# A change to a kernel

A Trainium2 kernel in Tile for eight cores. Each change is traced through the code before it is run; then its result is given, and at the end why.

## The inputs

From the reference program:

~~~python
kernel_name = 'mk_prb_d1_jaxref_r8_2837e1'
~~~

The reference program's inputs, by name, type and shape, before any split over the cores:

~~~text
L0_attn_hidden_states: bfloat16 [8, 512, 128]
L0_attn_Wq: bfloat16 [128, 128]
L0_attn_bq: bfloat16 [128]
L0_attn_Wk: bfloat16 [128, 128]
L0_attn_bk: bfloat16 [128]
L0_attn_Wv: bfloat16 [128, 128]
L0_attn_bv: bfloat16 [128]
L0_attn_Wo: bfloat16 [128, 128]
L0_attn_bo: bfloat16 [128]
L0_attn_Wpk: bfloat16 [128, 128]
L0_attn_bpk: bfloat16 [128]
L0_attn_Wpq: bfloat16 [128, 128]
L0_attn_bpq: bfloat16 [128]
L0_attn_rel_emb: bfloat16 [64, 128]
L0_attn_ln_g: bfloat16 [128]
L0_attn_ln_b: bfloat16 [128]
L0_ffn_router_w: bfloat16 [8, 128]
L0_ffn_w1_w: bfloat16 [8, 512, 128]
L0_ffn_w1_b: bfloat16 [8, 512]
L0_ffn_w2_w: bfloat16 [8, 128, 512]
L0_ffn_w2_b: bfloat16 [8, 128]
L0_ffn_wg_w: bfloat16 [8, 512, 128]
L0_ffn_wg_b: bfloat16 [8, 512]
~~~

## The kernel

This version passes the check below. Parts that the changes do not touch are left out, as marked.

~~~python
import ml_dtypes
import numpy as np
import concourse.bass as bass
from concourse import mybir
BF = mybir.dt.bfloat16
F32 = mybir.dt.float32
ACTF = mybir.ActivationFunctionType
ALU = mybir.AluOpType
AX = mybir.AxisListType
NH, HD, S, H = 16, 8, 512, 128
E, F = 8, 512
SCALE = float(1.0 / np.sqrt(np.float32(24.0)))
BUCKET_POS = [32, 33, 34, 35, 36, 37, 38, 39, 40, 41, 42, 43, 44, 45, 46, 47, 48, 49, 50, 50, 51, 51, 52, 52, 53, 53,
              54, 54, 55, 55, 55, 56, 56, 56, 57, 57, 57, 58, 58, 58, 59, 59, 59, 59, 60, 60, 60, 60, 61, 61, 61, 61,
              61, 62, 62, 62, 62, 62]
BUCKET_NEG = [32, 31, 30, 29, 28, 27, 26, 25, 24, 23, 22, 21, 20, 19, 18, 17, 16, 15, 14, 14, 13, 13, 12, 12, 11, 11,
              10, 10, 9, 9, 9, 8, 8, 8, 7, 7, 7, 6, 6, 6, 5, 5, 5, 5, 4, 4, 4, 4, 3, 3, 3, 3, 3, 2, 2, 2, 2, 2, 1, 1,
              1, 1, 1, 1]
def bucket(delta):
    if delta >= 0:
        return BUCKET_POS[delta] if delta < len(BUCKET_POS) else 63
    return BUCKET_NEG[-delta] if -delta < len(BUCKET_NEG) else 0
UZ = 383
UY = 191
WZ = 368
WY = 176
GROUPS = [(0, 0), (0, 1), (1, 0), (1, 1)]
# ... lines 28 to 88 left out
    for gi, (t, par) in enumerate(GROUPS):
# ... lines 90 to 104 left out
    for par in range(2):
# ... lines 106 to 108 left out
def input_shard_spec():
    return {"L0_attn_hidden_states": (("core_a", "core_b", "hbm"), None, None)}
def ppos(c, q):
    if c == 0:
        return q + 64
    if c == 1:
        return q if q < 64 else (q + 704 if q < 320 else q + 256)
    if c == 2:
        return q + 1792 if q < 192 else (q + 1344 if q < 448 else q + 2048)
    return q + 1984
PIECES = [(0, 0, 512), (1, 0, 64), (1, 64, 320), (1, 320, 512), (2, 0, 192), (2, 192, 448), (2, 448, 512),
          (3, 0, 512)]
def kernel(tc, ins, outs):
# ... lines 122 to 127 left out
    with tc.sbuf_pool(name="sb", bufs=1) as sb, \
# ... lines 129 to 134 left out
            tc.tile_pool(name="dr", bufs=1, space=bass.MemoryType.DRAM) as dr, \
            tc.manual_schedule():
        def T(shape, dt, name):
            return sb.tile(shape, dt, name=name, tag=name)
        def unit():
            return pu.tile([128, 2, 512], F32, name="unit", tag="unit")
        def bank(dt=F32, n=512):
            return pu.tile([128, 2 * n], dt, name="unit", tag="unit")[:, 0:n]
        rel = T([64, 128], BF, "rel")
        xt = T([128, 4, 128], BF, "xt")
# ... lines 145 to 148 left out
        W = {n: T([128, 128], BF, n) for n in ["Wq", "Wk", "Wpk", "Wpq", "Wv", "Wo"]}
# ... lines 150 to 173 left out
        def load_expert(e):
            for n in ("wg", "w1"):
                wT[n, e] = wp.tile([128, 1, 512], BF, name=n, tag=n)
                nc.sync.dma_start_transpose(wT[n, e][:], g["ffn_%s_w" % n][e])
            wT["w2", e] = wp.tile([128, 4, 128], BF, name="w2", tag="w2")
            nc.sync.dma_start_transpose(wT["w2", e][:], g["ffn_w2_w"][e])
        def C(n, rows_=128):
            o, w = off[n]
            return cb[0:rows_, o:o + w]
# ... lines 183 to 210 left out
        V1 = T([128, 4, 16, 32], BF, "V1")
        nc.gpsimd.memset(V1[:], 1.0)
        NBK = 4
        BKs = [T([128, 32 * 32 + 16], BF, "BK%d" % i) for i in range(NBK)]
        for b in BKs:
            nc.gpsimd.memset(b[:], 0.0)
        load_expert(0)
        nc.sync.dma_start(out=cb[:, n1:], in_=cb_d[:, n1:])
        load_expert(1)
        Wp = {}
        for n in ("Wk", "Wq"):
            Wp[n] = T([128, 128], BF, n + "p")
            nc.scalar.copy(Wp[n][:].rearrange("c (d h) -> c h d", d=8), W[n][:].rearrange("c (h d) -> c h d", d=8))
        re0 = T([64, 128], F32, "re0")
        nc.vector.tensor_scalar(re0[:], rel[:], rmv[:, 0:1], rrs[:, 0:1], op0=ALU.subtract, op1=ALU.mult)
        nc.vector.tensor_tensor(out=re0[:], in0=re0[:], in1=lng[:], op=ALU.mult)
        reb = T([64, 128], BF, "reb")
        nc.vector.tensor_tensor(out=reb[:], in0=re0[:], in1=lnb[:], op=ALU.add)
        xn = T([128, 4, 128], BF, "xn")
        for c in range(4):
            nc.vector.tensor_scalar(xn[:, c, :], xt[:, c, :], mv[:, c, 0:1], rs[:, c:c + 1],
                                    op0=ALU.subtract, op1=ALU.mult)
        pT2 = bank(BF, 1024)
        for c in range(4):
            nc.tensor.transpose(pT2[:, 128 * c:128 * c + 128], xt[:, c, :], C("ident"))
        nc.tensor.transpose(pT2[:, 512:520], rwn[:], C("ident", 8)[:, 0:8])
        nc.tensor.transpose(pT2[:, 520:552], bn_[:, 0, :], C("ident", 32)[:, 0:32])
        nc.tensor.transpose(pT2[:, 552:584], bn_[:, 1, :], C("ident", 32)[:, 0:32])
        pT = bank(BF, 1024)
        for c in range(4):
            nc.tensor.transpose(pT[:, 128 * c:128 * c + 128], xn[:, c, :], C("ident"))
# ... lines 242 to 245 left out
        xTr = T([128, 584], BF, "xTr")
        nc.scalar.copy(xTr[:], pT2[:, 0:584])
        nc.vector.tensor_copy(xnN[:].rearrange("q (p c) -> q p c", c=4),
                              pT[:, 0:512].rearrange("q (c p) -> q p c", c=4))
# ... lines 250 to 256 left out
        gtb = T([128, 4, 8], BF, "gtb")
        pl = bank()
        for c in range(4):
            nc.tensor.matmul(pl[:, 8 * c:8 * c + 8], lhsT=xTr[:, 128 * c:128 * c + 128], rhs=rwT, start=True, stop=True)
# ... lines 261 to 263 left out
        mrs = T([128, 4], F32, "mrs")
        nc.vector.tensor_tensor(out=mrs[:], in0=mv[:, :, 0], in1=rs[:], op=ALU.mult)
        lg2 = T([128, 2, 4, 8], F32, "lg2")
        nc.vector.tensor_tensor(out=lg2[:, 0], in0=lg[:, 0:4, :], in1=rs[:, :, None].to_broadcast([128, 4, 8]),
                                op=ALU.mult)
        nc.vector.tensor_tensor(out=lg2[:, 1], in0=lg[:, 4:5, :].to_broadcast([128, 4, 8]),
                                in1=mrs[:, :, None].to_broadcast([128, 4, 8]), op=ALU.mult)
        nc.vector.tensor_tensor(out=lgt[:], in0=lg2[:, 0], in1=lg2[:, 1], op=ALU.subtract)
        for c in range(4):
            nc.vector.max(mx[:, c, :], lgt[:, c, :])
        nc.vector.tensor_tensor(out=ex[:], in0=lgt[:], in1=mx[:, :, 0:1].to_broadcast([128, 4, 8]), op=ALU.subtract)
        nc.scalar.activation(ex[:], ex[:], ACTF.Exp)
        def gates():
            sm = T([128, 4], F32, "sm")
            nc.vector.reduce_sum(sm[:], ex[:], axis=AX.X)
            nc.vector.reciprocal(sm[:], sm[:])
            mk = T([128, 4, 8], F32, "mk")
            nc.vector.tensor_tensor(out=mk[:], in0=lgt[:], in1=mx[:, :, 1:2].to_broadcast([128, 4, 8]), op=ALU.is_ge)
            nc.vector.tensor_tensor(out=gt[:], in0=ex[:], in1=mk[:], op=ALU.mult)
            nc.vector.tensor_tensor(out=gt[:], in0=gt[:], in1=sm[:, :, None].to_broadcast([128, 4, 8]), op=ALU.mult)
            nc.vector.tensor_copy(gtb[:], gt[:])
        pE = T([128, UZ + UY], BF, "pE")
        pkE = pE[:, 0:UZ]
        pqE = pE[:, UZ:UZ + UY]
        p_d = dr.tile([128, UZ + UY], BF, name="p_d", tag="p_d")
# ... lines 289 to 291 left out
        def pos1():
            pr = bank(BF, 1024)
            nc.tensor.transpose(pr[:, 0:64], reb[:], C("ident", 64)[:, 0:64])
            nc.scalar.copy(reT[:], pr[:, 0:64])
        def pos2():
            ppo = bank()
            for i, n in enumerate(["Wpk", "Wpq"]):
                o = ppo[0:64, 128 * i:128 * i + 128]
                nc.tensor.matmul(o, lhsT=reT[:], rhs=W[n][:], start=True, stop=False)
                nc.tensor.matmul(o, lhsT=ones[:, 0:64], rhs=rows[:, i, :], start=False, stop=True)
            nc.scalar.copy(pos[:].rearrange("p (i d h) -> p i h d", i=2, d=8),
                           ppo[0:64, 0:256].rearrange("p (i h d) -> p i h d", i=2, d=8))
        def pos3():
            pe = unit()
            nc.tensor.matmul(pe[:, 0, 0:UZ], lhsT=pos[:, 0:128], rhs=C("oh1", 64), start=True, stop=True)
            nc.tensor.matmul(pe[:, 1, 0:UY], lhsT=pos[:, 128:256], rhs=C("oh2", 64), start=True, stop=True)
            nc.scalar.copy(pkE, pe[:, 0, 0:UZ])
            nc.scalar.copy(pqE, pe[:, 1, 0:UY])
            nc.sync.dma_start(out=p_d[:, :], in_=pE[:])
            nc.vector.tensor_copy(pcol[:, 0:1], pqE[:, UY - 1:UY])
            nc.vector.tensor_copy(pcol[:, 1:2], pqE[:, 0:1])
        colf = T([128, 4], F32, "colf")
        kp = T([128, 512], BF, "kp")
        qp = T([128, 512], BF, "qp")
        q_d = dr.tile([16, 128, 32], BF, name="q_d", tag="q_d")
        k_d = dr.tile([16, 128, 32], BF, name="k_d", tag="k_d")
        BQc = T([128, 16, 32], BF, "BQc")
        BKc = T([128, 16, 32], BF, "BKc")
        def kq1():
            pcl = bank()
            nc.tensor.matmul(pcl[:, 0:2], lhsT=C("perm"), rhs=cols[:, 0:2], start=True, stop=True)
            nc.scalar.copy(colf[:, 0:2], pcl[:, 0:2])
            pqk = unit()
            nc.tensor.matmul(pqk[:, 1, :], lhsT=Wp["Wk"][:], rhs=xnP, start=True, stop=True)
            nc.tensor.matmul(pqk[:, 0, :], lhsT=Wp["Wq"][:], rhs=xnP, start=True, stop=True)
            nc.scalar.activation(kp[:], pqk[:, 1, :], ACTF.Identity, bias=colf[:, 1:2])
            nc.scalar.activation(qp[:], pqk[:, 0, :], ACTF.Identity, bias=colf[:, 0:1])
            for d, a in ((k_d, kp), (q_d, qp)):
                nc.sync.dma_start(out=bass.AP(d[:, :, :].tensor, 15 * 4096, [[32, 128], [-4096, 16], [1, 32]]),
                                  in_=a[:].rearrange("p (r a) -> p r a", r=16))
        def fetch_qk():
            for dst, d in ((BKc, k_d), (BQc, q_d)):
                nc.sync.dma_start(out=dst[:].rearrange("p h a -> p (h a)"),
                                  in_=d[:, :, :].rearrange("r (d h) a -> (r d) (h a)", d=8))
        Z, ZZ = {}, {}
        def fetch(gi, j, eng):
            t, par = GROUPS[gi]
            h = 8 * t + par + 2 * j
            z = zp.tile([128, UZ + WY], BF, name="Z", tag="Z")
            eng.dma_start(out=z[:], in_=bass.AP(p_d[:, :].tensor, h * (UZ + UY),
                                                [[1, 16], [16 * (UZ + UY), 8], [1, UZ + WY]]))
            Z[gi, j] = z
            ZZ[gi, j] = z[:, UZ:UZ + WY]
        QB, QM, KA = {}, {}, {}
        qn = qp[:].rearrange("p (r a) -> p a r", r=16)
        kn = kp[:].rearrange("p (r a) -> p a r", r=16)
        KB, EX, EV = {}, {}, {}
        def prepA(t):
            pc = bank()
            for rot in range(2):
                s = C("S%d" % t)[:, 256 * rot:256 * rot + 128]
                nc.tensor.matmul(pc[:, 2 * rot:2 * rot + 1], lhsT=s, rhs=pkE[:, 0:1], start=True, stop=True)
                nc.tensor.matmul(pc[:, 2 * rot + 1:2 * rot + 2], lhsT=s, rhs=pkE[:, UZ - 1:UZ], start=True, stop=True)
            KB[t] = T([128, 4], F32, "kb%d" % t)
            nc.scalar.copy(KB[t][:], pc[:, 0:4])
        def prepX(t):
            e_ = T([128, 512], BF, "ex%d" % t)
            nc.vector.scalar_tensor_tensor(out=e_[:], in0=C("A%d" % t), scalar=pcol[:, 0:1], in1=C("S%d" % t),
                                           op0=ALU.mult, op1=ALU.add)
            nc.vector.scalar_tensor_tensor(out=e_[:, 0:384], in0=C("B%d" % t), scalar=pcol[:, 1:2],
                                           in1=e_[:, 0:384], op0=ALU.mult, op1=ALU.add)
            for i, v in enumerate(("up", "mid0", "mid1", "low")):
                EX[t, v] = e_[:, 128 * i:128 * i + 128]
        def prepB(t):
            ku = unit()
            nc.tensor.matmul(ku[:, 0, :], lhsT=C("S%d" % t)[:, 0:128], rhs=qn, start=True, stop=True)
            nc.tensor.matmul(ku[:, 1, :], lhsT=C("S%d" % t)[:, 384:512], rhs=qn, start=True, stop=True)
            for rot in range(2):
                qb = T([128, 640], BF, "QB%d%d" % (t, rot))
                nc.gpsimd.memset(qb[:, 0:64], 0.0)
                nc.gpsimd.memset(qb[:, 576:640], 0.0)
                nc.scalar.activation(qb[:, 64:576], ku[:, rot, :], ACTF.Identity, bias=cf[:, 2:3])
                QB[t, rot] = qb
                qm = T([128, 4, 128], BF, "QM%d%d" % (t, rot))
                nc.gpsimd.tensor_tensor(
                    out=qm[:], in0=qb[:, 128 * rot:128 * rot + 512].rearrange("p (c x) -> p c x", c=4),
                    in1=C("ind")[:, None, 128 * rot:128 * rot + 128].to_broadcast([128, 4, 128]), op=ALU.add)
                QM[t, rot] = qm
        def prepC(t):
            kl = unit()
            nc.tensor.matmul(kl[:, 0, :], lhsT=EX[t, "low"], rhs=kn, start=True, stop=True)
            nc.tensor.matmul(kl[:, 1, :], lhsT=EX[t, "up"], rhs=kn, start=True, stop=True)
            for i, v in enumerate(("low", "up")):
                EV[t, v] = T([128, 512], BF, "ka%s%d" % (v, t))
                b = KB[t][:, 2:3] if v == "low" else KB[t][:, 1:2]
                nc.scalar.activation(EV[t, v][:], kl[:, i, :], ACTF.Identity, bias=b)
        def prepD(t):
            km = unit()
            nc.tensor.matmul(km[:, 0, :], lhsT=EX[t, "mid0"], rhs=kn, start=True, stop=True)
            nc.tensor.matmul(km[:, 1, :], lhsT=EX[t, "mid1"], rhs=kn, start=True, stop=True)
            for rot in range(2):
                e_ = T([128, 512], BF, "kam%d%d" % (t, rot))
                nc.vector.tensor_tensor(out=e_[:].rearrange("p (c k) -> p c k", c=4),
                                        in0=km[:, rot, :].rearrange("p (c k) -> p c k", c=4),
                                        in1=C("mmid")[:, None, :].to_broadcast([128, 4, 128]), op=ALU.mult)
                EV[t, "mid%d" % rot] = e_
        def prepE(t, par):
            for v in ("low", "up", "mid0", "mid1"):
                kk = T([128, 512], BF, "KA%s%d%d" % (v, t, par))
                nc.gpsimd.tensor_scalar(kk[:], EV[t, v][:], cf[:, par:par + 1], 1.0, op0=ALU.mult, op1=ALU.mult)
                KA[v, t, par] = kk
        def values():
            pv_ = bank()
            for c in range(4):
                nc.tensor.matmul(pv_[:, 128 * c:128 * c + 128], lhsT=xnN[:, 128 * c:128 * c + 128],
                                 rhs=W["Wv"][:], start=True, stop=True)
            nc.scalar.copy(V1[:, :, :, 0:8], pv_[:].rearrange("p (c h d) -> p c h d", c=4, h=16))
        def far(gi, js):
            t, par = GROUPS[gi]
            us = [unit() for j in js]
            ops = {}
            for un, j in zip(us, js):
                def mm(o, c, v, rot, q0, q1, start, j=j):
                    b = (32 * j + 32 * rot) % 128
                    nc.tensor.matmul(o, lhsT=KA[v, t, par][b:b + 32, 128 * c:128 * c + 128],
                                     rhs=QB[t, rot][b:b + 32, 64 + q0:64 + q1], start=start, stop=True,
                                     skip_group_check=True, tile_position=(b, 0))
                ops[j] = [lambda mm=mm, un=un: mm(un[:, 0, 0:320], 0, "low", 1, 192, 512, True),
                          lambda mm=mm, un=un: mm(un[:, 1, 192:512], 3, "up", 0, 0, 320, True),
                          lambda mm=mm, un=un: mm(un[:, 0, 320:512], 1, "low", 1, 320, 512, False),
                          lambda mm=mm, un=un: mm(un[:, 1, 0:192], 2, "up", 0, 0, 192, False)]
            for i in range(4):
                for j in js:
                    ops[j][i]()
            Ps = []
            for un in us:
                P = pp.tile([128, 2560], BF, name="P", tag="P")
                p = P[:]
                nc.scalar.activation(bass.AP(p.tensor, p.offset + 256, [list(p.ap[0]), [1536, 2], [1, 512]]), un[:],
                                     ACTF.Exp, scale=SCALE)
                Ps.append(P)
            return Ps
        def expand(gi, j, n):
            hh = 8 * GROUPS[gi][0] + GROUPS[gi][1] + 2 * j
            BQ = wk.tile([128, 16, 32], BF, name="BQ", tag="BQ")
            nc.vector.tensor_tensor(out=BQ[:], in0=BQc[:, hh, None, :].to_broadcast([128, 16, 32]),
                                    in1=C("dmask")[:, :, None].to_broadcast([128, 16, 32]), op=ALU.mult)
            BK = BKs[n % NBK]
            nc.gpsimd.tensor_tensor(out=BK[:, 0:1024].rearrange("p (a x) -> p a x", a=32)[:, :, 16:32],
                                    in0=BKc[:, hh, :, None].to_broadcast([128, 32, 16]),
                                    in1=C("dmask")[:, None, :].to_broadcast([128, 32, 16]), op=ALU.mult)
            return BQ, BK
        def mid_base(gi, j, un):
            t, par = GROUPS[gi]
            g0 = 32 * j
            g1 = (32 * j + 32) % 128
            def mm(o, c, v, rot, rhs, start):
                b = g1 if rot else g0
                nc.tensor.matmul(o, lhsT=KA[v, t, par][b:b + 32, 128 * c:128 * c + 128], rhs=rhs, start=start,
                                 stop=False, skip_group_check=True, tile_position=(b, 0))
            qa = QM[t, 0][g0:g0 + 32]
            qb = QM[t, 1][g1:g1 + 32]
            ba = QB[t, 0][g0:g0 + 32]
            bb = QB[t, 1][g1:g1 + 32]
            ops = [lambda: mm(un[:, 0, 0:64], 1, "up", 0, ba[:, 64:128], True),
                   lambda: mm(un[:, 1, 448:512], 2, "low", 1, bb[:, 64 + 448:64 + 512], True),
                   lambda: mm(un[:, 0, 64:128], 0, "mid0", 0, qa[:, 0, 64:128], False),
                   lambda: mm(un[:, 1, 384:448], 3, "mid1", 1, qb[:, 3, 0:64], False)]
            for c in range(3):
                ops += [lambda c=c: mm(un[:, 0, 128 * c + 128:128 * c + 256], c + 1, "mid0", 0, qa[:, c + 1, :], False),
                        lambda c=c: mm(un[:, 1, 128 * c:128 * c + 128], c, "mid1", 1, qb[:, c, :], False)]
            return ops
        def mid_c2p(gi, j, BQ, un):
            for o in range(-64, 192, 16):
                c0 = 1 if o < 0 else 0
                c1 = 3 if o >= 128 else 4
                b, col = (0, o + 64) if o < 64 else (1, o - 64)
                ov = un[:, b, :].rearrange("p (c x) -> p c x", c=4)[:, c0:c1, col:col + 16]
                a0 = 8 * c0 + o // 16
                n = c1 - c0
                rhs = BQ[:, :, a0:a0 + 8 * (n - 1) + 1:8].rearrange("p r c -> p c r")
                nc.tensor.matmul(ov, lhsT=Z[gi, j][:, 176 - o:176 - o + 128], rhs=rhs, start=False, stop=False,
                                 skip_group_check=True)
        def mid_p2c(gi, j, BK, un):
            for c in range(4):
                for i in range(2):
                    for s in range(4):
# ... lines 479 to 482 left out
                        for b, x0, x1 in ((0, lo, min(hi, 64)), (1, max(lo, 64), hi)):
# ... lines 484 to 487 left out
                            nc.tensor.matmul(un[32 * s:32 * s + 32, b, col:col + x1 - x0], lhsT=BK[:, a:a + 32],
                                             rhs=ZZ[gi, j][:, y:y + x1 - x0], start=False, stop=(i == 1),
                                             skip_group_check=True, tile_position=(0, 32 * s))
        def mid(gi, js, exp_ops, Ps):
            us = [unit() for j in js]
            o2 = [mid_base(gi, j, un) for j, un in zip(js, us)]
            for i in range(len(o2[0])):
                for o in o2:
                    o[i]()
            for j, un, (BQ, BK) in zip(js, us, exp_ops):
                mid_c2p(gi, j, BQ, un)
            for j, un, (BQ, BK), P in zip(js, us, exp_ops, Ps):
                mid_p2c(gi, j, BK, un)
                p = P[:]
                nc.scalar.activation(bass.AP(p.tensor, p.offset, [list(p.ap[0]), [128, 2], [768, 4], [1, 128]]),
                                     un[:].rearrange("p b (c x) -> p b c x", c=4), ACTF.Exp, scale=SCALE)
        ctxT = {}
        pvu = {}
        def pv(gi, Pd, part):
            t, par = GROUPS[gi]
            if part == 0:
                pvu[gi] = unit()
            pvb = pvu[gi][:, 0, :]
            zb = pvu[gi][:, 1, :]
            if part < 2:
                for c, q0, q1 in PIECES[4 * part:4 * part + 4]:
                    for j in range(4):
                        h = 8 * t + par + 2 * j
                        a = ppos(c, q0)
                        nc.tensor.matmul(pvb[32 * j:32 * j + 32, q0:q1], lhsT=V1[:, c, h, :],
                                         rhs=Pd[j][:, a:a + q1 - q0], start=(c == 0), stop=(c == 3),
                                         skip_group_check=True, tile_position=(0, 32 * j))
            if part == 1:
                cz = w2p.tile([128, 512], BF, name="cz", tag="cz")
                nc.vector.tensor_copy(cz[:], pvb)
                pvu[gi, "cz"] = cz
            if part == 2:
                nc.tensor.matmul(zb, lhsT=C("selz"), rhs=pvu[gi, "cz"][:], start=True, stop=True)
                rz = w2p.tile([128, 512], F32, name="rz", tag="rz")
                nc.vector.reciprocal(rz[:], zb)
                ctxT[gi] = T([128, 4, 128], BF, "ctxT%d" % gi)
                nc.vector.tensor_tensor(out=ctxT[gi][:], in0=pvb.rearrange("p (x c) -> p c x", c=4),
                                        in1=rz[:].rearrange("p (x c) -> p c x", c=4), op=ALU.mult)
        acc = T([128, 4, 128], F32, "acc")
        def ffn_in(e, fc, hT):
            u = unit()
            nc.tensor.matmul(u[:, 0, :], lhsT=wT["wg", e][:, 0, 128 * fc:128 * fc + 128], rhs=xnT[:],
                             start=True, stop=True)
            nc.tensor.matmul(u[:, 1, :], lhsT=wT["w1", e][:, 0, 128 * fc:128 * fc + 128], rhs=xnT[:],
                             start=True, stop=True)
            y = wk.tile([128, 512], BF, name="y", tag="y")
            i = 4 * e + fc
            nc.scalar.activation(y[:], u[:, 0, :], ACTF.Gelu, bias=bgf[:, i:i + 1])
            nc.vector.scalar_tensor_tensor(out=hT[:, fc, :], in0=u[:, 1, :], scalar=bgf[:, 32 + i:33 + i], in1=y[:],
                                           op0=ALU.add, op1=ALU.mult)
        def ffn_out(e, hT, last=None):
            pe_ = bank()
            cs = range(4)
            for c in cs:
                for fc in range(4):
                    nc.tensor.matmul(pe_[:, 128 * c:128 * c + 128], lhsT=hT[:, fc, 128 * c:128 * c + 128],
                                     rhs=wT["w2", e][:, fc, :], start=(fc == 0), stop=(fc == 3),
                                     skip_group_check=True)
            if last:
                for c in cs:
                    nc.vector.scalar_tensor_tensor(out=last[c // 2][:, c % 2, :], in0=pe_[:, 128 * c:128 * c + 128],
                                                   scalar=gt[:, c, e:e + 1], in1=acc[:, c, :],
                                                   op0=ALU.mult, op1=ALU.add)
                return
            ys = w2p.tile([128, 3, 128], F32, name="ys", tag="ys")
            for c in cs:
                if c < 1:
                    nc.vector.scalar_tensor_tensor(out=acc[:, c, :], in0=pe_[:, 128 * c:128 * c + 128],
                                                   scalar=gt[:, c, e:e + 1], in1=acc[:, c, :],
                                                   op0=ALU.mult, op1=ALU.add)
                else:
                    nc.scalar.activation(ys[:, c - 1, :], pe_[:, 128 * c:128 * c + 128], ACTF.Copy,
                                         scale=gt[:, c, e:e + 1])
            nc.gpsimd.tensor_tensor(out=acc[:, 1:4, :], in0=acc[:, 1:4, :], in1=ys[:], op=ALU.add)
        def new_h():
            return w2p.tile([128, 4, 512], BF, name="hT", tag="hT")
        def acc0():
            pgt = bank(BF, 1024)
            for c in range(4):
                nc.tensor.transpose(pgt[0:8, 128 * c:128 * c + 128], gtb[:, c, :], C("ident"))
            gT = T([8, 512], BF, "gT")
            nc.vector.tensor_copy(gT[:], pgt[0:8, 0:512])
            pb2 = bank()
            for c in range(4):
                nc.tensor.matmul(pb2[:, 128 * c:128 * c + 128], lhsT=gT[:, 128 * c:128 * c + 128], rhs=b2[:],
                                 start=True, stop=True)
            nc.vector.tensor_tensor(out=acc[:], in0=pb2[:].rearrange("p (c d) -> p c d", c=4), in1=xt[:], op=ALU.add)
        WoE = T([128, 4, 128], BF, "WoE")
        brow = T([1, 128], BF, "brow")
        def outproj0():
            pw = bank()
            for gi in range(4):
                nc.tensor.matmul(pw[:, 128 * gi:128 * gi + 128], lhsT=C("selo%d" % gi), rhs=W["Wo"][:],
                                 start=True, stop=True)
            nc.scalar.copy(WoE[:], pw[:].rearrange("p (g d) -> p g d", g=4))
            pb = bank()
            nc.tensor.matmul(pb[0:1, 0:128], lhsT=cols[:, 2:3], rhs=W["Wo"][:], start=True, stop=False)
            nc.tensor.matmul(pb[0:1, 0:128], lhsT=ones[:, 0:1], rhs=rows[:, 2, :], start=False, stop=True)
            nc.scalar.copy(brow[:], pb[0:1, 0:128])
        def outproj():
            po = bank()
            for c in range(4):
                o = po[:, 128 * c:128 * c + 128]
                nc.tensor.matmul(o, lhsT=ones[:, 0:128], rhs=brow[:], start=True, stop=False, skip_group_check=True)
                for gi in range(4):
                    nc.tensor.matmul(o, lhsT=ctxT[gi][:, c, :], rhs=WoE[:, gi, :], start=False, stop=(gi == 3),
                                     skip_group_check=True)
            nc.vector.tensor_tensor(out=acc[:], in0=po[:].rearrange("p (c d) -> p c d", c=4), in1=acc[:], op=ALU.add)
        def zfetch(gi):
            for j in range(4):
                fetch(gi, j, nc.sync)
        E_PRE = 6
        side = {
            0: [pos1, kq1, gates, pos2],
            1: [acc0, pos3, lambda: prepX(0), lambda: prepA(0)],
            2: [lambda: prepB(0), values, lambda: prepC(0), lambda: prepD(0)],
            3: [lambda: prepE(0, 0), lambda: (prepA(1), prepX(1)), lambda: prepB(1), outproj0],
            4: [lambda: prepE(0, 1), lambda: prepC(1), lambda: prepD(1), None],
            5: [lambda: prepE(1, 0), None, lambda: prepE(1, 1), None],
        }
        loads = {0: [lambda: load_expert(2)],
                 1: [fetch_qk, lambda: zfetch(0), lambda: load_expert(3)],
                 2: [lambda: load_expert(4), lambda: zfetch(1)],
                 3: [lambda: load_expert(5), lambda: zfetch(2)],
                 4: [lambda: load_expert(6), lambda: zfetch(3)],
                 5: [lambda: load_expert(7)]}
        pairs = [(gi, js) for gi in range(4) for js in ((0, 2), (1, 3))]
        exq, Pt = {}, {}
        def expands(p):
            gi, js = pairs[p]
            exq[p] = [expand(gi, j, 2 * p + i) for i, j in enumerate(js)]
        def Pd(gi):
            d = {}
            for p in (2 * gi, 2 * gi + 1):
                for j, P in zip(pairs[p][1], Pt[p]):
                    d[j] = P
            return d
        pend = None
        for e in range(E_PRE):
            hT = new_h()
            for fc in range(4):
                ffn_in(e, fc, hT)
                if fc == 1 and pend:
                    ffn_out(*pend)
                f = side[e][fc]
                if f:
                    f()
                if e == 5 and fc == 1:
                    expands(0)
            for f in loads[e]:
                f()
            pend = (e, hT)
        Pt[0] = far(*pairs[0])
        ffn_out(*pend)
        for p, (gi, js) in enumerate(pairs):
            if p + 1 < 8:
                expands(p + 1)
            mid(gi, js, exq.pop(p), Pt[p])
            if p + 1 < 8:
                Pt[p + 1] = far(*pairs[p + 1])
            if p >= 2:
                pv((p - 2) // 2, Pd((p - 2) // 2), p % 2)
            if p >= 4 and p % 2 == 0:
                pv((p - 4) // 2, None, 2)
        mine = [T([128, 2, 128], BF, "mine%d" % i) for i in range(2)]
        pend = None
        for e in range(E_PRE, E):
            hT = new_h()
            for fc in range(4):
                ffn_in(e, fc, hT)
                if fc == 1 and pend:
                    ffn_out(*pend)
                if e == E_PRE and fc == 0:
                    pv(2, None, 2)
                    pv(3, Pd(3), 0)
                    pv(3, Pd(3), 1)
                if e == E_PRE and fc == 2:
                    pv(3, None, 2)
                if e == E_PRE + 1 and fc == 2:
                    outproj()
            pend = (e, hT)
        ffn_out(*pend, last=mine)
        every = [pp.tile([128, 2560], BF, name="P", tag="P")[:, 0:2048].rearrange("p (b f) -> p b f", b=8)
                 for i in range(2)]
        ov = out.rearrange("b (p c) d -> p b (c d)", p=128)
        with tc.collective(replica_groups=[list(range(8))], shared_outs=every, sems=2) as cc:
            for i in range(2):
                cc.remote_dma_broadcast_einops(every[i], mine[i][:].rearrange("p c d -> p (c d)"),
                                               remote_sem=cc.sems[i], repeat="R p f -> S p R f")
            for i in range(2):
# ... lines 683 to 686 left out
~~~

## The check

Each version is built for the chip and then run in the instruction-level simulator with its race detector on. The run must end, and the outputs must be finite and agree with the reference within bounds. A version can fail by a data race, a semaphore race, a deadlock, NaN or inf, wrong values, a read of memory that it has not written, or a refusal by the build. The simulator fills memory that was never written with NaN and refuses most reads of bytes that still belong to an earlier tile. Tile gives a tile its slot at its first write; tiles of one tag take their slots in the order in which the code first writes them, while other ready work may be reordered; a deadlock over slots is found when the kernel is built.

## Change 1, to the kernel above

~~~diff
--- before.py
+++ after.py
@@ -292,6 +292,7 @@
         def pos1():
             pr = bank(BF, 1024)
             nc.tensor.transpose(pr[:, 0:64], reb[:], C("ident", 64)[:, 0:64])
+            yield
             nc.scalar.copy(reT[:], pr[:, 0:64])
         def pos2():
             ppo = bank()
@@ -299,12 +300,14 @@
                 o = ppo[0:64, 128 * i:128 * i + 128]
                 nc.tensor.matmul(o, lhsT=reT[:], rhs=W[n][:], start=True, stop=False)
                 nc.tensor.matmul(o, lhsT=ones[:, 0:64], rhs=rows[:, i, :], start=False, stop=True)
+            yield
             nc.scalar.copy(pos[:].rearrange("p (i d h) -> p i h d", i=2, d=8),
                            ppo[0:64, 0:256].rearrange("p (i h d) -> p i h d", i=2, d=8))
         def pos3():
             pe = unit()
             nc.tensor.matmul(pe[:, 0, 0:UZ], lhsT=pos[:, 0:128], rhs=C("oh1", 64), start=True, stop=True)
             nc.tensor.matmul(pe[:, 1, 0:UY], lhsT=pos[:, 128:256], rhs=C("oh2", 64), start=True, stop=True)
+            yield
             nc.scalar.copy(pkE, pe[:, 0, 0:UZ])
             nc.scalar.copy(pqE, pe[:, 1, 0:UY])
             nc.sync.dma_start(out=p_d[:, :], in_=pE[:])
@@ -320,10 +323,11 @@
         def kq1():
             pcl = bank()
             nc.tensor.matmul(pcl[:, 0:2], lhsT=C("perm"), rhs=cols[:, 0:2], start=True, stop=True)
-            nc.scalar.copy(colf[:, 0:2], pcl[:, 0:2])
             pqk = unit()
             nc.tensor.matmul(pqk[:, 1, :], lhsT=Wp["Wk"][:], rhs=xnP, start=True, stop=True)
             nc.tensor.matmul(pqk[:, 0, :], lhsT=Wp["Wq"][:], rhs=xnP, start=True, stop=True)
+            yield
+            nc.scalar.copy(colf[:, 0:2], pcl[:, 0:2])
             nc.scalar.activation(kp[:], pqk[:, 1, :], ACTF.Identity, bias=colf[:, 1:2])
             nc.scalar.activation(qp[:], pqk[:, 0, :], ACTF.Identity, bias=colf[:, 0:1])
             for d, a in ((k_d, kp), (q_d, qp)):
@@ -352,6 +356,7 @@
                 s = C("S%d" % t)[:, 256 * rot:256 * rot + 128]
                 nc.tensor.matmul(pc[:, 2 * rot:2 * rot + 1], lhsT=s, rhs=pkE[:, 0:1], start=True, stop=True)
                 nc.tensor.matmul(pc[:, 2 * rot + 1:2 * rot + 2], lhsT=s, rhs=pkE[:, UZ - 1:UZ], start=True, stop=True)
+            yield
             KB[t] = T([128, 4], F32, "kb%d" % t)
             nc.scalar.copy(KB[t][:], pc[:, 0:4])
         def prepX(t):
@@ -366,6 +371,7 @@
             ku = unit()
             nc.tensor.matmul(ku[:, 0, :], lhsT=C("S%d" % t)[:, 0:128], rhs=qn, start=True, stop=True)
             nc.tensor.matmul(ku[:, 1, :], lhsT=C("S%d" % t)[:, 384:512], rhs=qn, start=True, stop=True)
+            yield
             for rot in range(2):
                 qb = T([128, 640], BF, "QB%d%d" % (t, rot))
                 nc.gpsimd.memset(qb[:, 0:64], 0.0)
@@ -381,6 +387,7 @@
             kl = unit()
             nc.tensor.matmul(kl[:, 0, :], lhsT=EX[t, "low"], rhs=kn, start=True, stop=True)
             nc.tensor.matmul(kl[:, 1, :], lhsT=EX[t, "up"], rhs=kn, start=True, stop=True)
+            yield
             for i, v in enumerate(("low", "up")):
                 EV[t, v] = T([128, 512], BF, "ka%s%d" % (v, t))
                 b = KB[t][:, 2:3] if v == "low" else KB[t][:, 1:2]
@@ -389,6 +396,7 @@
             km = unit()
             nc.tensor.matmul(km[:, 0, :], lhsT=EX[t, "mid0"], rhs=kn, start=True, stop=True)
             nc.tensor.matmul(km[:, 1, :], lhsT=EX[t, "mid1"], rhs=kn, start=True, stop=True)
+            yield
             for rot in range(2):
                 e_ = T([128, 512], BF, "kam%d%d" % (t, rot))
                 nc.vector.tensor_tensor(out=e_[:].rearrange("p (c k) -> p c k", c=4),
@@ -405,6 +413,7 @@
             for c in range(4):
                 nc.tensor.matmul(pv_[:, 128 * c:128 * c + 128], lhsT=xnN[:, 128 * c:128 * c + 128],
                                  rhs=W["Wv"][:], start=True, stop=True)
+            yield
             nc.scalar.copy(V1[:, :, :, 0:8], pv_[:].rearrange("p (c h d) -> p c h d", c=4, h=16))
         def far(gi, js):
             t, par = GROUPS[gi]
@@ -502,32 +511,27 @@
                 nc.scalar.activation(bass.AP(p.tensor, p.offset, [list(p.ap[0]), [128, 2], [768, 4], [1, 128]]),
                                      un[:].rearrange("p b (c x) -> p b c x", c=4), ACTF.Exp, scale=SCALE)
         ctxT = {}
-        pvu = {}
-        def pv(gi, Pd, part):
+        czs = {}
+        def pv(gi, Pd):
             t, par = GROUPS[gi]
-            if part == 0:
-                pvu[gi] = unit()
-            pvb = pvu[gi][:, 0, :]
-            zb = pvu[gi][:, 1, :]
-            if part < 2:
-                for c, q0, q1 in PIECES[4 * part:4 * part + 4]:
-                    for j in range(4):
-                        h = 8 * t + par + 2 * j
-                        a = ppos(c, q0)
-                        nc.tensor.matmul(pvb[32 * j:32 * j + 32, q0:q1], lhsT=V1[:, c, h, :],
-                                         rhs=Pd[j][:, a:a + q1 - q0], start=(c == 0), stop=(c == 3),
-                                         skip_group_check=True, tile_position=(0, 32 * j))
-            if part == 1:
-                cz = w2p.tile([128, 512], BF, name="cz", tag="cz")
-                nc.vector.tensor_copy(cz[:], pvb)
-                pvu[gi, "cz"] = cz
-            if part == 2:
-                nc.tensor.matmul(zb, lhsT=C("selz"), rhs=pvu[gi, "cz"][:], start=True, stop=True)
-                rz = w2p.tile([128, 512], F32, name="rz", tag="rz")
-                nc.vector.reciprocal(rz[:], zb)
-                ctxT[gi] = T([128, 4, 128], BF, "ctxT%d" % gi)
-                nc.vector.tensor_tensor(out=ctxT[gi][:], in0=pvb.rearrange("p (x c) -> p c x", c=4),
-                                        in1=rz[:].rearrange("p (x c) -> p c x", c=4), op=ALU.mult)
+            pvb = bank()
+            for c, q0, q1 in PIECES:
+                for j in range(4):
+                    h = 8 * t + par + 2 * j
+                    a = ppos(c, q0)
+                    nc.tensor.matmul(pvb[32 * j:32 * j + 32, q0:q1], lhsT=V1[:, c, h, :],
+                                     rhs=Pd[j][:, a:a + q1 - q0], start=(c == 0), stop=(c == 3),
+                                     skip_group_check=True, tile_position=(0, 32 * j))
+            czs[gi] = w2p.tile([128, 512], BF, name="cz", tag="cz")
+            nc.vector.tensor_copy(czs[gi][:], pvb)
+        def norm(gi):
+            zb = bank()
+            nc.tensor.matmul(zb, lhsT=C("selz"), rhs=czs[gi][:], start=True, stop=True)
+            rz = w2p.tile([128, 512], F32, name="rz", tag="rz")
+            nc.vector.reciprocal(rz[:], zb)
+            ctxT[gi] = T([128, 4, 128], BF, "ctxT%d" % gi)
+            nc.gpsimd.tensor_tensor(out=ctxT[gi][:], in0=czs[gi][:].rearrange("p (x c) -> p c x", c=4),
+                                    in1=rz[:].rearrange("p (x c) -> p c x", c=4), op=ALU.mult)
         acc = T([128, 4, 128], F32, "acc")
         def ffn_in(e, fc, hT):
             u = unit()
@@ -535,6 +539,7 @@
                              start=True, stop=True)
             nc.tensor.matmul(u[:, 1, :], lhsT=wT["w1", e][:, 0, 128 * fc:128 * fc + 128], rhs=xnT[:],
                              start=True, stop=True)
+            yield
             y = wk.tile([128, 512], BF, name="y", tag="y")
             i = 4 * e + fc
             nc.scalar.activation(y[:], u[:, 0, :], ACTF.Gelu, bias=bgf[:, i:i + 1])
@@ -542,20 +547,20 @@
                                            op0=ALU.add, op1=ALU.mult)
         def ffn_out(e, hT, last=None):
             pe_ = bank()
-            cs = range(4)
-            for c in cs:
+            for c in range(4):
                 for fc in range(4):
                     nc.tensor.matmul(pe_[:, 128 * c:128 * c + 128], lhsT=hT[:, fc, 128 * c:128 * c + 128],
                                      rhs=wT["w2", e][:, fc, :], start=(fc == 0), stop=(fc == 3),
                                      skip_group_check=True)
+            yield
             if last:
-                for c in cs:
+                for c in range(4):
                     nc.vector.scalar_tensor_tensor(out=last[c // 2][:, c % 2, :], in0=pe_[:, 128 * c:128 * c + 128],
                                                    scalar=gt[:, c, e:e + 1], in1=acc[:, c, :],
                                                    op0=ALU.mult, op1=ALU.add)
                 return
             ys = w2p.tile([128, 3, 128], F32, name="ys", tag="ys")
-            for c in cs:
+            for c in range(4):
                 if c < 1:
                     nc.vector.scalar_tensor_tensor(out=acc[:, c, :], in0=pe_[:, 128 * c:128 * c + 128],
                                                    scalar=gt[:, c, e:e + 1], in1=acc[:, c, :],
@@ -564,19 +569,34 @@
                     nc.scalar.activation(ys[:, c - 1, :], pe_[:, 128 * c:128 * c + 128], ACTF.Copy,
                                          scale=gt[:, c, e:e + 1])
             nc.gpsimd.tensor_tensor(out=acc[:, 1:4, :], in0=acc[:, 1:4, :], in1=ys[:], op=ALU.add)
+        def run(gen):
+            for _ in gen:
+                pass
+        lag = []
+        def step(gen):
+            next(gen, None)
+            if lag:
+                run(lag.pop())
+            lag.append(gen)
+        def flush():
+            while lag:
+                run(lag.pop())
         def new_h():
             return w2p.tile([128, 4, 512], BF, name="hT", tag="hT")
-        def acc0():
+        gT = T([8, 512], BF, "gT")
+        def acc0a():
             pgt = bank(BF, 1024)
             for c in range(4):
                 nc.tensor.transpose(pgt[0:8, 128 * c:128 * c + 128], gtb[:, c, :], C("ident"))
-            gT = T([8, 512], BF, "gT")
-            nc.vector.tensor_copy(gT[:], pgt[0:8, 0:512])
+            yield
+            nc.scalar.copy(gT[:], pgt[0:8, 0:512])
+        def acc0b():
             pb2 = bank()
             for c in range(4):
                 nc.tensor.matmul(pb2[:, 128 * c:128 * c + 128], lhsT=gT[:, 128 * c:128 * c + 128], rhs=b2[:],
                                  start=True, stop=True)
-            nc.vector.tensor_tensor(out=acc[:], in0=pb2[:].rearrange("p (c d) -> p c d", c=4), in1=xt[:], op=ALU.add)
+            yield
+            nc.vector.tensor_tensor(out=acc[:], in0=pb2.rearrange("p (c d) -> p c d", c=4), in1=xt[:], op=ALU.add)
         WoE = T([128, 4, 128], BF, "WoE")
         brow = T([1, 128], BF, "brow")
         def outproj0():
@@ -584,10 +604,11 @@
             for gi in range(4):
                 nc.tensor.matmul(pw[:, 128 * gi:128 * gi + 128], lhsT=C("selo%d" % gi), rhs=W["Wo"][:],
                                  start=True, stop=True)
-            nc.scalar.copy(WoE[:], pw[:].rearrange("p (g d) -> p g d", g=4))
             pb = bank()
             nc.tensor.matmul(pb[0:1, 0:128], lhsT=cols[:, 2:3], rhs=W["Wo"][:], start=True, stop=False)
             nc.tensor.matmul(pb[0:1, 0:128], lhsT=ones[:, 0:1], rhs=rows[:, 2, :], start=False, stop=True)
+            yield
+            nc.scalar.copy(WoE[:], pw.rearrange("p (g d) -> p g d", g=4))
             nc.scalar.copy(brow[:], pb[0:1, 0:128])
         def outproj():
             po = bank()
@@ -597,25 +618,33 @@
                 for gi in range(4):
                     nc.tensor.matmul(o, lhsT=ctxT[gi][:, c, :], rhs=WoE[:, gi, :], start=False, stop=(gi == 3),
                                      skip_group_check=True)
-            nc.vector.tensor_tensor(out=acc[:], in0=po[:].rearrange("p (c d) -> p c d", c=4), in1=acc[:], op=ALU.add)
+            yield
+            nc.vector.tensor_tensor(out=acc[:], in0=po.rearrange("p (c d) -> p c d", c=4), in1=acc[:], op=ALU.add)
         def zfetch(gi):
             for j in range(4):
                 fetch(gi, j, nc.sync)
         E_PRE = 6
+        def plain(*fs):
+            def gen():
+                for f in fs:
+                    f()
+                return
+                yield
+            return gen
         side = {
-            0: [pos1, kq1, gates, pos2],
-            1: [acc0, pos3, lambda: prepX(0), lambda: prepA(0)],
-            2: [lambda: prepB(0), values, lambda: prepC(0), lambda: prepD(0)],
-            3: [lambda: prepE(0, 0), lambda: (prepA(1), prepX(1)), lambda: prepB(1), outproj0],
-            4: [lambda: prepE(0, 1), lambda: prepC(1), lambda: prepD(1), None],
-            5: [lambda: prepE(1, 0), None, lambda: prepE(1, 1), None],
+            0: [pos1, kq1, plain(gates), pos2],
+            1: [acc0a, pos3, acc0b, plain(lambda: prepX(0))],
+            2: [lambda: prepA(0), lambda: prepB(0), lambda: prepC(0), lambda: prepD(0)],
+            3: [values, plain(lambda: prepE(0, 0), lambda: prepX(1)), lambda: prepA(1), lambda: prepB(1)],
+            4: [lambda: prepC(1), lambda: prepD(1), outproj0, plain(lambda: prepE(0, 1))],
+            5: [plain(lambda: expands(0)), plain(lambda: prepE(1, 0)), plain(lambda: prepE(1, 1)), None],
         }
         loads = {0: [lambda: load_expert(2)],
                  1: [fetch_qk, lambda: zfetch(0), lambda: load_expert(3)],
                  2: [lambda: load_expert(4), lambda: zfetch(1)],
-                 3: [lambda: load_expert(5), lambda: zfetch(2)],
-                 4: [lambda: load_expert(6), lambda: zfetch(3)],
-                 5: [lambda: load_expert(7)]}
+                 3: [lambda: load_expert(5)],
+                 4: [],
+                 5: []}
         pairs = [(gi, js) for gi in range(4) for js in ((0, 2), (1, 3))]
         exq, Pt = {}, {}
         def expands(p):
@@ -631,47 +660,57 @@
         for e in range(E_PRE):
             hT = new_h()
             for fc in range(4):
-                ffn_in(e, fc, hT)
-                if fc == 1 and pend:
-                    ffn_out(*pend)
+                step(ffn_in(e, fc, hT))
+                if fc == 2 and pend:
+                    step(ffn_out(*pend))
                 f = side[e][fc]
                 if f:
-                    f()
-                if e == 5 and fc == 1:
-                    expands(0)
+                    step(f())
             for f in loads[e]:
                 f()
             pend = (e, hT)
+        flush()
+        step(ffn_out(*pend))
         Pt[0] = far(*pairs[0])
-        ffn_out(*pend)
+        flush()
+        load_expert(6)
+        load_expert(7)
         for p, (gi, js) in enumerate(pairs):
             if p + 1 < 8:
                 expands(p + 1)
             mid(gi, js, exq.pop(p), Pt[p])
             if p + 1 < 8:
                 Pt[p + 1] = far(*pairs[p + 1])
-            if p >= 2:
-                pv((p - 2) // 2, Pd((p - 2) // 2), p % 2)
-            if p >= 4 and p % 2 == 0:
-                pv((p - 4) // 2, None, 2)
+            if p >= 2 and p % 2 == 0:
+                pv(p // 2 - 1, Pd(p // 2 - 1))
+            if p >= 2 and p % 2 == 1:
+                norm(p // 2 - 1)
+                if p < 6:
+                    zfetch(p // 2 + 1)
+            if p == 1:
+                zfetch(2)
         mine = [T([128, 2, 128], BF, "mine%d" % i) for i in range(2)]
-        pend = None
-        for e in range(E_PRE, E):
+        e = E_PRE
+        hT = new_h()
+        g0 = ffn_in(e, 0, hT)
+        next(g0)
+        pv(3, Pd(3))
+        run(g0)
+        step(ffn_in(e, 1, hT))
+        norm(3)
+        step(ffn_in(e, 2, hT))
+        step(ffn_in(e, 3, hT))
+        for e in range(E_PRE + 1, E):
+            pend = (e - 1, hT)
             hT = new_h()
             for fc in range(4):
-                ffn_in(e, fc, hT)
-                if fc == 1 and pend:
-                    ffn_out(*pend)
-                if e == E_PRE and fc == 0:
-                    pv(2, None, 2)
-                    pv(3, Pd(3), 0)
-                    pv(3, Pd(3), 1)
-                if e == E_PRE and fc == 2:
-                    pv(3, None, 2)
-                if e == E_PRE + 1 and fc == 2:
-                    outproj()
-            pend = (e, hT)
-        ffn_out(*pend, last=mine)
+                step(ffn_in(e, fc, hT))
+                if fc == 2:
+                    step(ffn_out(*pend))
+                if fc == 1 and e == E_PRE + 1:
+                    step(outproj())
+        flush()
+        run(ffn_out(E - 1, hT, last=mine))
         every = [pp.tile([128, 2560], BF, name="P", tag="P")[:, 0:2048].rearrange("p (b f) -> p b f", b=8)
                  for i in range(2)]
         ov = out.rearrange("b (p c) d -> p b (c d)", p=128)
~~~

### Trace

1. Hunks in order.
- pos1, pos2, pos3, kq1, prepA, prepB, prepC, prepD and values become generators: matmuls into a "unit" tile, `yield`, then evacuation. In kq1 the copy to `colf` moves behind the `pqk` matmuls.
- `pv` loses its parts and takes a `bank()`. The new `norm` takes another bank and multiplies on GpSimd from `czs[gi]` and `rz`.
- ffn_in and ffn_out get a `yield`; `run`, `lag`, `step` and `flush` appear.
- acc0 is split into acc0a (`gT`) and acc0b (`acc`). outproj0 and outproj get a `yield`.
- `side` and `loads` are rearranged, and `plain` wraps pieces without PSUM.
- The main loop steps ffn_out at `fc == 2`. Loads 6 and 7 and the zfetches of groups 2 and 3 move into the pair loop region. The tail loop is rewritten.

2. What `step` emits. `next(gen, None)` emits the head of the new generator, then `run(lag.pop())` emits the tail of the previous one, then the new one waits in `lag`. So every tail comes one step late, behind the head of the following generator. Two questions follow for each pair. Does a head read what the previous tail writes? Does a tail read what a later tail writes? `plain` emits all its work in the head, since `return` precedes `yield`; `next(gen, None)` absorbs the end of the generator, and a later `run` of it does nothing.

3. Expert 0, by hand. The heads go ffn_in(0,0), pos1, ffn_in(0,1), kq1, ffn_in(0,2), gates, ffn_in(0,3), pos2. The tail of pos1 (`reT`) follows the head of ffn_in(0,1), and the pos2 head that reads `reT` comes last. kq1's tail writes `colf` before the two Identity activations that use it as bias. gates writes `gt` and `gtb` directly. At the end `lag` holds pos2 and `pend = (0, hT)`.

4. Expert 1, by hand.
- fc 0: step ffn_in(1,0) emits the pos2 tail, so `pos` exists. step acc0a reads `gtb`, written in step 3, and emits the ffn_in(1,0) tail.
- fc 1: step ffn_in(1,1) emits the acc0a tail, `nc.scalar.copy(gT[:], pgt[0:8, 0:512])`. step pos3 reads `pos` and emits the ffn_in(1,1) tail.
- fc 2: step ffn_in(1,2) emits the pos3 tail (`pE`, `p_d`, `pcol`). The line `if fc == 2 and pend:` is true, with `pend` for expert 0, so step(ffn_out(0)) emits its matmuls and the ffn_in(1,2) tail. Then `side[1][2]` is acc0b: its head writes `pb2`, and the same step runs the tail of ffn_out(0).
- fc 3: step ffn_in(1,3) emits the acc0b tail.

5. Does the ffn_out(0) tail find `acc` written? It emits `nc.vector.scalar_tensor_tensor(out=acc[:, c, :], ..., in1=acc[:, c, :], ...)` for c = 0 and then `nc.gpsimd.tensor_tensor(out=acc[:, 1:4, :], in0=acc[:, 1:4, :], in1=ys[:], op=ALU.add)`. Both read `acc`. The candidate writers are the acc0b tail, the outproj tail and ffn_out itself; `acc = T([128, 4, 128], F32, "acc")` is created just above ffn_in, and no earlier printed line names it. The acc0b tail, `nc.vector.tensor_tensor(out=acc[:], in0=pb2..., in1=xt[:], op=ALU.add)`, is emitted at fc 3, one step after. outproj comes in expert 7. So 512 bytes per partition of `acc` are read by VectorE, and the other 1536 by GpSimd, with no writer before them. The former code ran acc0 at side[1][0], ahead of ffn_out(0) at fc 1. This is a missing definition in emission order: a dependency tracker sees the acc0b write as coming after the read and keeps it after.

6. What follows from that read. The memory holds the simulator's NaN fill, since `acc` has a tag of its own in a pool with one buffer. The acc0b tail later overwrites all of `acc`, so even if the run went on, expert 0's contribution would be lost and the output would be finite and wrong. The first event, however, is the unwritten read.

7. Experts 2 to 5, remaining order questions.
- prepX(0) reads `pcol`, written in step 4. The prepA(0) tail (`KB[0]`) runs at step ffn_in(2,1), before prepC's tail reads it.
- The prepD(0) tail runs at step ffn_in(3,0), before prepE(0,0) at fc 1 of expert 3.
- prepA(1) at fc 2 and prepB(1) at fc 3 of expert 3 precede prepC(1) in expert 4; prepX(1) supplies `EX`. The prepD(1) tail runs at step ffn_in(4,2), before prepE(1,0) in expert 5.
- For ffn_out(e) the head needs all four slices of `hT`: the ffn_in(e,3) tail runs no later than step ffn_in(e+1,0). All of these close.

8. Could PSUM slots lock up the build earlier? The pool's buffer count is in left-out lines, but PSUM has 8 banks of 2 KiB per partition, so at most four two-bank units. The largest demand with a lagging unit is kq1 or outproj0: one lagging plus two new, three. At `step(ffn_out(*pend))` followed by far, one plus two. mid takes two with nothing lagging, then far two more after mid's are consumed. The former mid, far and a long-lived pv unit together needed as many, so the demand does not rise past that.

9. Fetches in the pair loop. At p = 1 `zfetch(2)` runs; at p = 3, `zfetch(p // 2 + 1)` is `zfetch(2)` again, and at p = 5 it is `zfetch(3)`. Group 2 is thus loaded twice with identical bytes from `p_d`, and mid at p = 4 reads the second copy. mid at p = 6 reads group 3, loaded at p = 5. The duplicate wastes time without altering values. Loads 6 and 7 come after the flush, with every reader of experts 0 to 5 already emitted, so their slots can be freed.

10. norm and the new operands. GpSimd reads `czs[gi]` and `rz`, both SBUF, and writes `ctxT[gi]` in SBUF; the PSUM bank `zb` is read only by VectorE's reciprocal. This respects the rule in the Trainium skill's PSUM page that GpSimd cannot touch PSUM. pv(0) at p = 2 precedes norm(0) at p = 3, and so on; pv(3) precedes norm(3).

11. Tail. outproj is stepped at fc 1 of expert 7, after norm(3) has written `ctxT[3]`; its tail runs at step ffn_in(7,2), before ffn_out(6)'s tail. `flush()` precedes `run(ffn_out(E - 1, hT, last=mine))`. This part is ordered.

12. Weighing. One fault is certain on every schedule: the tail of ffn_out(0) reads `acc` before acc0b's tail first writes it. The unwritten read is met first; the NaN produced by it is its consequence, and the lost expert would show only if the run continued. No earlier build refusal or slot cycle appears in the printed lines. The forecast is a failure by a read of memory never written, with a report as NaN on the way as the nearest alternative.

Verdict before the run: it reads memory that it has not written, or goes out of bounds (chance of passing: 3 in 100).

### Result

The version read memory that it had not written, or went out of bounds.

~~~text
concourse.bass_interp.WorkerFailure: Worker process crashed during simulation: 1 (exit code 1), 2 (exit code 1), 3 (exit code 1), 4 (exit code 1), 5 (exit code 1), 6 (exit code 1), 7 (exit code 1), 8 (exit code 1)
Worker 1 raised RuntimeError: Attempt to read data for sbuf tensor acc_281 (id: 71) accessed memory that's uninitialized
(The other workers' errors are in this exception's `raised`, and on stderr.)
~~~

## Trying a fix

Step 5 found this fault: `acc_281` (id 71), reported uninitialized by Worker 1, is its `acc`. A repair must emit acc0b's tail before ffn_out(0)'s; exchanging acc0b and pos3 does so and leaves the late ffn_out and the lagging evacuations alone.

~~~diff
--- before.py
+++ after.py
@@ -634,5 +634,5 @@
         side = {
             0: [pos1, kq1, plain(gates), pos2],
-            1: [acc0a, pos3, acc0b, plain(lambda: prepX(0))],
+            1: [acc0a, acc0b, pos3, plain(lambda: prepX(0))],
             2: [lambda: prepA(0), lambda: prepB(0), lambda: prepC(0), lambda: prepD(0)],
             3: [values, plain(lambda: prepE(0, 0), lambda: prepX(1)), lambda: prepA(1), lambda: prepB(1)],
~~~

The gT copy is emitted at ffn_in(1,1), ahead of acc0b's head; acc0b's tail follows at ffn_in(1,2), before ffn_out(0). The pos3 tail now comes at ffn_in(1,3), still before prepX(0) and the fetches read `pcol` and `p_d`. No step needs more PSUM. What remains is a later fault that the stop hid: the repeated group 2 fetch, or the extra bf16 rounding in norm. These look harmless. Chance of passing: 88 in 100.

The patched version passed the check.

The run confirms that the patched order builds, meets no unwritten read and agrees with the reference; the patched version was not run on a chip. The patch cures the fault: `acc` is written before expert 0 is added. It gives up one place of earliness for pos3, whose tail now follows the head of ffn_in(1,3). By the printed order, stepping ffn_out at `fc == 3` would also put it behind acc0b's tail, untested.

## Why change 1 failed

The rule comes from the code and the check: `step` runs a tail one step after its head, and the simulator refuses a read of unwritten bytes, so an accumulator's first write must be emitted before the first addition to it. In the first kernel acc0 ran whole at `side[1][0]`, ahead of ffn_out(0) at fc 1.

A chip would be harmed too (not run): the later acc0b write covers all of `acc`, so expert 0's contribution is lost.

The trace in hindsight. The forecast was right, by the real cause. Steps 4 and 5 decided it, and they hold. The recounted figures hold: 512 plus 1536 bytes per partition of `acc`, and group 2 fetched at p = 1 and again at p = 3. That duplicate, from step 9, stays in the patched version and did no harm there. Step 8 leaned on left-out pool sizes; the later pass shows that they suffice for the patched order. The lost sum in step 6 was not seen, since the simulator stopped at the read.

To carry over. When evacuations are delayed by one step, write out the emission order of heads and tails, and check that the piece which first writes an accumulator precedes the first piece, head or tail, that adds to it.
